# A change to a kernel

A Trainium2 kernel in raw Bass. Each change is traced through the code before it is run; then its result is given, and at the end why.

## The inputs

The reference program's inputs, by name, type and shape:

~~~text
L0_attn_a_x: float32 [4, 256, 256]
L0_attn_a_W_in: float32 [9248, 256]
L0_attn_a_conv_w: float32 [512, 1, 4]
L0_attn_a_conv_b: float32 [512]
L0_attn_a_A_log: float32 [32]
L0_attn_a_D_param: float32 [512]
L0_attn_a_dt_bias: float32 [32]
L0_attn_a_W_out: float32 [256, 512]
L0_attn_b_Wq: float32 [2048, 256]
L0_attn_b_Wk: float32 [2048, 256]
L0_attn_b_Wv: float32 [4096, 256]
L0_attn_b_Wo: float32 [256, 4096]
L0_attn_b_Wq_conv: float32 [2048, 128, 4]
L0_attn_b_bq_conv: float32 [2048]
L0_attn_b_Wk_conv: float32 [2048, 128, 4]
L0_attn_b_bk_conv: float32 [2048]
L0_attn_b_Wg: float32 [16, 256]
L0_attn_b_bg: float32 [16]
L0_attn_b_Wb: float32 [16, 256]
L0_attn_b_bb: float32 [16]
L0_ffn_gate_w: float32 [16, 256]
L0_ffn_sgate_w: float32 [1, 256]
L0_ffn_w13: float32 [16, 352, 256]
L0_ffn_w2: float32 [16, 256, 176]
L0_ffn_shared_gate_up_w: float32 [1408, 256]
L0_ffn_shared_down_w: float32 [256, 704]
~~~

## The kernel

This version passes the check below. Parts that the changes do not touch are left out, as marked.

~~~python
import math
from contextlib import ExitStack
import numpy as np
import concourse.bass as bass
from concourse import mybir
F32 = mybir.dt.float32
I32 = mybir.dt.int32
U32 = mybir.dt.uint32
FR = mybir.dt.float32r
BF16 = mybir.dt.bfloat16
ALU = mybir.AluOpType
ACT = mybir.ActivationFunctionType
AX_X = mybir.AxisListType.X
P = 128
BATCH, SEQ, DM = 4, 256, 256
TOKENS = BATCH * SEQ
KT = DM // P
CHUNK = 512
CHUNKS = TOKENS // CHUNK
# ... lines 20 to 27 left out
A_GROUP = P // A_HD
# ... lines 29 to 50 left out
TILE_PAIRS = TOKENS * TOP_K // P
HALF_E = E_HIDDEN // 2
E_STRIDE = KT * 2 * E_HIDDEN
ROW, ROW_ID, ROW_PR, ROW_NORM = 288, DM, DM + 1, DM + 1 + EXPERTS
DUMMY_ROWS = P
XG, YS, CHAINS, W_GROUPS = 8, 4, 2, 4
GROUP_E = EXPERTS // W_GROUPS
INIT_TILES = 8
RC_J, RC_SLOT, RC_MORE, RC_TILE, RC_W, RC_KEEP, RC_KEEP_EB, RC_AFTER, RC_ONES, RC_IDS = 0, 8, 24, 40, 72, 96, 224, 352, 480, 608
N_RC = RC_IDS
QKW, VOW, CONVW = KT * 2 * P, 2 * B_VT * DM, 2 * B_TAPS * P
TRI = 3 * P
N_CONST = 2 * P
N_APAR = A_TILES * (A_TAPS + 2) + 2
N_BPAR = 2
CHUNK_BLOCKS = CHUNK // P
HALF = SEQ // P
def build_layer(nc, xT, consts, a_vg, a_dt, a_heads, a_wo, a_par, ffn_w, router_w, route_c, moe_up, moe_down, b_qk, b_vo, b_conv,
                b_bg, b_par, out):
    ctx = ExitStack()
    with ctx:
        sems = {}
        def sem(name):
            if name not in sems:
                sems[name] = ctx.enter_context(nc.semaphore(name))
            return sems[name]
        def at_byte(name, offset, shape, dt=F32):
            return nc.alloc_sbuf_tensor_at(name, shape, dt, offset=SB_BASE + offset)
        def pair_at(name, offset, shape):
            n = 4 * math.prod(shape[1:])
            return at_byte(name + "_hi", offset, shape, FR), at_byte(name + "_lo", offset + n, shape, FR)
        x = at_byte("x", 0, [P, BLOCKS, DM])
        xn = pair_at("xn", 8192, [P, KT, TOKENS])
        const = at_byte("const", 24576, [P, N_CONST])
        ident = const[:, 0:P]
        causal = const[:, P:2 * P]
        zero_x = at_byte("zero_x", 25600, [P, CHUNK], BF16)
        zero_w = at_byte("zero_w", 26624, [P, P], BF16)
        warm = at_byte("warm", 26880, [P, 4])
        ps = ctx.enter_context(nc.psum_tensor("ps", [P, 8, CHUNK], F32))
        causal_ps = ps[:, 2, TRI:CHUNK]
        a_rows_d = nc.dram_tensor("a_rows_d", (P, SEQ), F32, kind="Internal").ap()
        b_rows_d = nc.dram_tensor("b_rows_d", (P, SEQ), F32, kind="Internal").ap()
        tokid = at_byte("tokid", 26944, [P, BLOCKS], I32)
        slots_d = [nc.dram_tensor(f"slots_d{f}", (TILES * P, ROW), F32, kind="Internal").ap() for f in range(2)]
        sums_d = [[nc.dram_tensor(f"sums_d{f}{q}", (TOKENS + DUMMY_ROWS, DM), F32, kind="Internal").ap() for q in range(CHAINS)]
                  for f in range(2)]
        Z = 27008
        rows = at_byte("rows", Z, [P, BLOCKS, ROW])
        ln_n = rows[:, :, 0:DM]
        ln_st = at_byte("ln_st", Z + 185024, [P, BLOCKS, 6])
        ln_mv = at_byte("ln_mv", Z + 185216, [P, BLOCKS, 2])
        ln_v = at_byte("ln_v", Z + 185280, [P, BLOCKS])
# ... lines 104 to 110 stand in the diff
        a_vg_raw = at_byte("a_vg_raw", Z + 12288, [P, A_TILES, KT, 2, P])
        a_vg_w = pair_at("a_vg_w", Z + 20480, [P, A_TILES, KT, 2, P])
        a_dt_raw = at_byte("a_dt_raw", Z + 36864, [P, KT, P])
        a_dt_w = pair_at("a_dt_w", Z + 37888, [P, KT, P])
        ys = pair_at("ys", Z + 44032, [P, CHUNK])
        valT = at_byte("valT", Z + 48128, [P, A_TILES, TOKENS])
        gateT = at_byte("gateT", Z + 64512, [P, A_TILES, TOKENS])
        rows_a = at_byte("rows_a", Z + 80896, [P, 3, 2, SEQ])
        aw = pair_at("aw", Z + 87040, [P, A_GROUP, KT, 2, P])
        vpad = at_byte("vpad", Z + 119808, [P, A_TILES, BATCH, PADDED])
        aw_raw = at_byte("aw_raw", Z + 136384, [P, 2, KT, 2, P])
        awo_raw = at_byte("awo_raw", Z + 140480, [P, DM])
        awo = pair_at("awo", Z + 141504, [P, DM])
        yT = at_byte("yT", Z + 143552, [P, CHUNK])
        ncum_a = at_byte("ncum_a", Z + 145600, [P, BLOCKS, 32])
        apar = at_byte("apar", Z + 146624, [P, N_APAR])
        neg_a = at_byte("neg_a", Z + 146752, [P, 1])
        dec_z = at_byte("dec_z", Z + 146784, [P, SEQ])
        dec_e = at_byte("dec_e", Z + 147808, [P, SEQ])
        valz = at_byte("valz", Z + 173408, [P, 2, 2, CHUNK_BLOCKS, QUAD, 2 * A_HD])
        slot_init = at_byte("slot_init", Z + 181888, [P, ROW])
        a_conv_w = apar[:, 0:A_TILES * A_TAPS].rearrange("p (t j) -> p t j", j=A_TAPS)
        a_conv_b = apar[:, A_TILES * A_TAPS:A_TILES * (A_TAPS + 1)]
        a_d = apar[:, A_TILES * (A_TAPS + 1):A_TILES * (A_TAPS + 2)]
        a_log = apar[:, N_APAR - 2:N_APAR - 1]
        a_dt_b = apar[:, N_APAR - 1:N_APAR]
        planes = (at_byte("planes_hi", Z, [P, 2, BATCH, 3, PLANE], FR),
                  at_byte("planes_lo", Z + 38272, [P, 2, BATCH, 3, PLANE], FR))
        e_b = at_byte("e_b", Z + 12672, [P, 2, TRI])
        m_b = at_byte("m_b", Z + 15744, [P, 2, TRI])
        ms_b = pair_at("ms_b", Z + 18816, [P, 2, TRI])
        bg_z = at_byte("bg_z", Z + 12672, [P, 2, SEQ])
        bg_e = at_byte("bg_e", Z + 14720, [P, 2, SEQ])
        bg_cum = at_byte("bg_cum", Z + 16768, [P, SEQ])
        bg_ones = at_byte("bg_ones", Z + 17792, [P, SEQ])
        rows_b = at_byte("rows_b", Z + 24960, [P, CHUNKS, 2, SEQ])
        wsum = [pair_at(f"wsum{p}", Z + 29056 + 4096 * p, [P, 2, B_TAPS // 2, P]) for p in range(2)]
        ncum_b = at_byte("ncum_b", Z + 37248, [P, BLOCKS, 32])
        wbg_raw = at_byte("wbg_raw", Z + 87040, [P, KT, 2, P])
        wbg = pair_at("wbg", Z + 89088, [P, KT, 2, P])
        wqk_raw = at_byte("wqk_raw", Z + 93184, [P, KT, 2, P])
        wqk = pair_at("wqk", Z + 95232, [P, KT, 2, P])
        wvo_raw = at_byte("wvo_raw", Z + 99328, [P, 2, B_VT, DM])
        wvo = pair_at("wvo", Z + 103424, [P, 2, B_VT, DM])
        wconv_raw_all = at_byte("wconv_raw", Z + 111616, [P, CONVW + 2])
        wconv_raw = wconv_raw_all[:, 0:CONVW].rearrange("p (s j m) -> p s j m", s=2, j=B_TAPS)
        wsum_raw = at_byte("wsum_raw", Z + 115744, [P, 2, B_TAPS // 2, P])
        conv_bias = at_byte("conv_bias", Z + 117792, [P, 2, 2])
        bpar = at_byte("bpar", Z + 117824, [P, N_BPAR])
        fold = pair_at("fold", Z + 71424, [P, KT, DM])
        qsum = at_byte("qsum", Z + 75520, [P, CHUNKS, 2, PAIRS])
        q32 = at_byte("q32", Z + 50944, [P, CHUNKS, 2, 2, PAIRS])
        conv_y = at_byte("conv_y", Z + 55040, [P, CHUNKS, 2, PAIRS, 2])
        qf = at_byte("qf", Z + 59136, [P, 2, CHUNK])
        wconv = [pair_at(f"wconv{p}", Z + (63232, 120192)[p], [P, 2, B_TAPS, P]) for p in range(2)]
        vtok = [(at_byte("vtok0_hi", Z + 77568, [P, BLOCKS, DM], FR), at_byte("vtok0_lo", Z + 128384, [P, BLOCKS, DM], FR)),
                pair_at("vtok1", Z + 136576, [P, BLOCKS, DM])]
        qk = [pair_at(f"qk{p}", Z + 152960 + 16384 * p, [P, 2, TOKENS]) for p in range(2)]
        f_s = at_byte("f_s", Z + 9216, [P, CHUNKS, CHUNK])
        f_h = at_byte("f_h", Z + 13312, [P, CHUNKS, CHUNK])
# ... lines 171 to 190 left out
        after = rc[:, RC_AFTER:RC_AFTER + P]
# ... lines 192 to 213 left out
        y_last = pair_at("y_last", Z + 119808, [P, LAST, DM])
        rw = pair_at("rw", Z + 87040, [P, KT, P])
        fgu = pair_at("fgu", Z + 89088, [P, 2, KT, 2, P])
        fd = pair_at("fd", Z + 97280, [P, 2, DM])
        fh = pair_at("fh", Z + 101376, [P, 2, TOKENS])
# ... lines 219 to 223 left out
        def f32(ap):
            return ap.bitcast(F32)
        def mm3(o, w, v, first, last=True):
            nc.tensor.matmul(o, w[0], v[0], start=first, stop=False, skip_group_check=True)
            nc.tensor.matmul(o, w[0], v[1], start=False, stop=False, skip_group_check=True)
            return nc.tensor.matmul(o, w[1], v[0], start=False, stop=last, skip_group_check=True)
        def mm_hi(o, w, v, first):
            nc.tensor.matmul(o, w[0], v[0], start=first, stop=False, skip_group_check=True)
            nc.tensor.matmul(o, w[1], v[0], start=False, stop=False, skip_group_check=True)
        def mm_lo(o, w, v, last):
            return nc.tensor.matmul(o, w[0], v[1], start=False, stop=last, skip_group_check=True)
        def at(t, *idx):
            return tuple(v[idx] for v in t[:2])
        def half_view(ap):
            return ap.rearrange("p (h n) -> p h n", n=P)
        def halves(t):
            return tuple(half_view(v) for v in t[:2])
        def first_m(ap):
            return half_view(ap[:, 0:TRI])[:, 0:3:2, :]
        def cols(c):
            return slice(c * CHUNK, (c + 1) * CHUNK)
# ... lines 245 to 279 left out
        def of_batch_x(b):
            return x[:, HALF * b:HALF * (b + 1), :]
        def halves_of(bank):
            return ps[:, bank, :].rearrange("p (i m) -> p i m", i=HALF)
        def keep_busy(pe, n, bank):
            for _ in range(n):
                nc.tensor.matmul(ps[:, bank, :], zero_w[:], zero_x[:], start=True, stop=True)
        def block_of(c, i):
            return slice(c * CHUNK + i * P, c * CHUNK + (i + 1) * P)
# ... lines 289 to 291 left out
        def norm_hi_act(act, n, c):
            for u in range(2 * c, 2 * c + 2):
                act.wait_ge(sem("ln_turn"), BATCH * n + u + 1)
                nc.scalar.copy(xn[0][:, :, tokens_of(u)], turned(n, u)).then_inc(sem("ln_hi"), 1)
# ... lines 296 to 313 left out
        def norm_rows_dve(dve, n, c):
# ... lines 315 to 323 left out
            for b in blocks:
                nc.vector.tensor_scalar(ln_n[:, b], x[:, b], ln_mv[:, b, 0:1], ln_r[:, b:b + 1],
                                        ALU.subtract, ALU.mult).then_inc(sem("ln_norm"), 1)
        def norm_lo_dve(dve, n, c):
            for u in range(2 * c, 2 * c + 2):
                dve.wait_ge(sem("ln_hi"), BATCH * n + u + 1)
                nc.vector.tensor_tensor(xn[1][:, :, tokens_of(u)], turned(n, u), f32(xn[0][:, :, tokens_of(u)]),
                                        ALU.subtract).then_inc(sem("ln_done"), 1)
        def normed(eng, n, c=CHUNKS - 1):
            eng.wait_ge(sem("ln_done"), BATCH * n + 2 * c + 2)
        def split_hi(dst, src, hi_sem):
            return nc.scalar.copy(dst[0], src).then_inc(sem(hi_sem), 1)
        def split_lo(pool, dst, src, hi_sem, count, done_sem):
            pool.wait_ge(sem(hi_sem), count)
            return nc.gpsimd.tensor_tensor(dst[1], src, f32(dst[0]), ALU.subtract).then_inc(sem(done_sem), 1)
        def a_pe(pe):
            pe.wait_ge(sem("a_pro_w"), 1)
            products = A_PRODUCTS
            for n, (t, s, c) in enumerate(products):
                if n == products.index((-1, 0, 1)):
                    norm_pe(pe, 0, 1)
                if n >= 8:
                    pe.wait_ge(sem("a_pro_read"), n - 7)
                if c == 0 and t >= 0 and s == 0:
                    pe.wait_ge(sem("a_pro_w"), 2 + t)
                if t < 0:
                    pe.wait_ge(sem("ln_hi"), 2 * c + 2)
                    for k in range(KT):
                        mm_hi(ps[:, n, :], at(a_dt_w, slice(None), k), at(xn, slice(None), k, cols(c)), k == 0)
                    normed(pe, 0, c)
                    for k in range(KT):
                        ins = mm_lo(ps[:, n, :], at(a_dt_w, slice(None), k), at(xn, slice(None), k, cols(c)), k == KT - 1)
                else:
                    for k in range(KT):
                        ins = mm3(ps[:, n % 8, :], at(a_vg_w, slice(None), t, k, s), at(xn, slice(None), k, cols(c)),
                                  k == 0, k == KT - 1)
                ins.then_inc(sem("a_pro_done"), 1)
            pe.wait_ge(sem("a_pro_read"), len(products) - 8 + 1)
            pe.wait_ge(sem("decay_dve"), DECAY["a_cum"])
            cum_transpose_pe(dec_e, 2).then_inc(sem("decay_pe"), 1)
            for q in range(LEAD):
                if q < 2:
                    pe.wait_ge(sem("a_pro_read"), len(products) - 1 + q)
                a_project_pe(pe, q)
            a_state_pe(pe, 0)
            a_transpose_pe(pe, 0)
            for p in range(PHASES):
                a_phase_pe(pe, p)
            a_value_pe(pe, ALL_UNITS // QUAD_UNITS - 1)
        LAST_OUT = (3, 5)
        def a_last_pe(pe):
            for m in range(2):
                a_out_pe(pe, PHASES - 1, m, LAST_OUT[m])
        A_PRODUCTS = ([(-1, 0, 0), (0, 0, 0), (-1, 0, 1), (0, 0, 1)]
                      + [(t, 0, c) for t in range(1, A_TILES) for c in range(CHUNKS)]
                      + [(t, 1, c) for t in range(A_TILES) for c in range(CHUNKS)])
        def of_step(k):
            return k // (2 * A_GROUP), k // A_GROUP % 2, k % A_GROUP
        def head_of(k):
            g, c, j = of_step(k)
            return g * A_GROUP + j
        def fill_of(k):
            g, c, j = of_step(k)
            if g == 0 and c == 0:
                return j + FILLED if j + FILLED < A_GROUP else None
            late = k - 2 * A_GROUP * (g - 1 + c) - A_GROUP
            return (g + c) * A_GROUP + FILL_AT.index(late) if late in FILL_AT and g + c < A_TILES else None
        FILL_AT, FILLED = (0, 2, 4, 6, 8, 9, 10, 11), 4
        LEAD = 4
        def a_project_pe(pe, q):
            k, s = q // 2, q % 2
            g, c, j = of_step(k)
# ... lines 396 to 401 stand in the diff
            ins.then_inc(sem("a_p_done"), 1)
        def a_out_pe(pe, p, m, bank):
            if p == PHASES - 1:
                pe.wait_ge(sem("ys_split"), p + 1 + m)
            elif m == 0:
                pe.wait_ge(sem("ys_split"), p + 1)
            if m == 0:
                pe.wait_ge(sem("awo_split"), p // 2 + 1)
            if bank == 3:
                a_misc_free(pe, p, m)
            for i in range(2):
                ins = mm3(ps[:, bank, i * DM:(i + 1) * DM], at(ys, slice(None), slice((2 * m + i) * P, (2 * m + i + 1) * P)),
                          at(awo, slice(None)), i == 0, i == 1)
            ins.then_inc(sem("a_wo_done"), 1)
        def a_misc_free(pe, p, m):
            pe.wait_ge(sem("valz_made"), min(p + 3, PHASES))
            if 2 * p + m > 0:
                pe.wait_ge(sem("x_updated1"), 2 * p + m)
        def a_transpose_pe(pe, p):
            g, c = p // 2, p % 2
            pe.wait_ge(sem("a_val"), g + 1)
            if p >= 3:
                pe.wait_ge(sem("x_updated1"), 2 * (p - 2))
            for i in range(CHUNK_BLOCKS):
                ins = nc.tensor.transpose(ps[:, 3, i * P:(i + 1) * P], valT[:, g, block_of(c, i)], ident)
            ins.then_inc(sem("val_T"), 1)
        def a_state_pe(pe, u):
            k, b = u // 2, u % 2
            p, l0 = k % 3, b * SEQ
# ... lines 431 to 441 stand in the diff
                pe.wait_ge(sem("a_m_done"), QUAD_UNITS * (q + 1) - 1 + b)
                if half == 0 and b == 0:
                    pe.wait_ge(sem("valz_made"), p + 1)
                if half == 0 and p > 0:
                    pe.wait_ge(sem("y_read"), 2 * (p - 1) + b + 1)
                for t in range(QUAD):
                    m = m_a[:, (QUAD_UNITS * q + 2 * t + b) % M_RING]
                    nc.tensor.matmul(half_view(ps[quarter(t), 6 + b, 0:SEQ]), valz[:, p % 2, half, 2 * b, t], first_m(m),
                                     start=half == 0, stop=False, skip_group_check=True)
                for t in range(QUAD):
                    m = m_a[:, (QUAD_UNITS * q + 2 * t + b) % M_RING]
                    ins = nc.tensor.matmul(ps[quarter(t), 6 + b, P:SEQ], valz[:, p % 2, half, 2 * b + 1, t], m[:, P:2 * P],
                                           start=False, stop=half == 1, skip_group_check=True)
                ins.then_inc(sem("a_y_done"), 1)
        def quarter(t):
            return slice(32 * t, 32 * t + 32)
        def a_phase_pe(pe, p):
            for n in range(PHASE_UNITS):
                u = PHASE_UNITS * p + n
                if u > 0:
                    a_state_pe(pe, u)
                if u + LEAD < ALL_UNITS:
                    a_project_pe(pe, u + LEAD)
                if n == T_UNIT and p + 1 < PHASES:
                    a_transpose_pe(pe, p + 1)
                if n in OUT_UNITS and p > 0:
                    a_out_pe(pe, p - 1, OUT_UNITS.index(n), 3)
                if u > QUAD_UNITS and u % QUAD_UNITS == VALUE_UNIT:
                    a_value_pe(pe, u // QUAD_UNITS - 1)
        def a_prepare_act(act):
            act.wait_ge(sem("a_pro_loaded"), 32)
            split_hi(at(a_dt_w, slice(None)), a_dt_raw[:], "a_pro_hi")
            norm_root_act(act, 0, 1)
            for t in range(A_TILES):
                split_hi(at(a_vg_w, slice(None), t), a_vg_raw[:, t], "a_pro_hi")
        def a_prepare_rest_act(act):
            for h in range(2):
                a_fill_act(act, h)
        def a_fill_act(act, h):
            act.wait_ge(sem(f"aw_loaded{h % 2}"), 16 * (h // 2 + 1))
            split_hi(at(aw, slice(None), h % A_GROUP), aw_raw[:, h % 2], "aw_hi")
        def a_act(act):
            act.wait_ge(sem("a_params"), 16)
            act.wait_ge(sem("dve_made"), MADE["vpad"])
            for n, (t, s, c) in enumerate(A_PRODUCTS):
                act.wait_ge(sem("a_pro_done"), n + 1)
                if t < 0:
                    for b in range(2 * c, 2 * c + 2):
                        ins = nc.scalar.activation(dec_z[of_batch(b), :], ps[of_batch(b), n, (b % 2) * SEQ:(b % 2 + 1) * SEQ],
                                                   ACT.Identity, bias=a_dt_b[of_batch(b)])
                elif s == 0:
                    ins = nc.scalar.copy(vpad[:, t, 2 * c:2 * c + 2, A_TAPS - 1:PADDED],
                                         ps[:, n % 8, :].rearrange("p (b l) -> p b l", l=SEQ))
                else:
                    ins = nc.scalar.activation(gateT[:, t, cols(c)], ps[:, n % 8, :], ACT.Silu)
                ins.then_inc(sem("a_pro_read"), 1)
                if (t, s, c) == (0, 0, 1):
                    act.wait_ge(sem("decay_dve"), DECAY["a_abs"])
                    nc.scalar.activation(dec_e[:], dec_e[:], ACT.Exp, scale=-1.0).then_inc(sem("decay_act"), 1)
                    nc.scalar.activation(neg_a[:], a_log, ACT.Exp)
                    act.wait_ge(sem("decay_act"), DECAY["a_exp"])
                    nc.scalar.activation(dec_e[:], dec_e[:], ACT.Ln, bias=1.0).then_inc(sem("decay_act"), 1)
                if s == 1 and c == 1 and t < A_TILES - 1:
                    a_silu_act(act, t)
            for h in range(2, FILLED):
                a_fill_act(act, h)
            act.wait_ge(sem("decay_pe"), DECAY["a_cumT"])
            ncum_act(ncum_a, 2).then_inc(sem("decay_act"), 1)
            a_project_act(act, 0)
            a_silu_act(act, A_TILES - 1)
            a_project_act(act, 1)
            warm_act(act, ACT.Exp)
            act.wait_ge(sem("decay_act"), DECAY["a_ncum"])
            a_project_act(act, 2)
            a_decays_act(act, 0)
            a_project_act(act, 3)
            a_valz_act(act, 0)
            for p in range(PHASES):
                a_phase_act(act, p)
        def a_silu_act(act, t):
            act.wait_ge(sem("a_conv"), t + 1)
            nc.scalar.activation(valT[:, t, :], valT[:, t, :], ACT.Silu, bias=a_conv_b[:, t:t + 1]).then_inc(sem("a_val"), 1)
# ... lines 524 to 530 stand in the diff
            if p >= 2:
                act.wait_ge(sem("a_y_done"), 4 * (p - 1))
            act.wait_ge(sem("val_T"), p + 1)
            nc.scalar.copy(valz_diagonal(p % 2), ps[:, 3, :].rearrange("p (n h d) -> p h n d", h=2, d=A_HD)
                           ).then_inc(sem("valz_made"), 1)
        def a_decays_act(act, u):
            k, b = u // 2, u % 2
            act.wait_ge(sem("a_bounded"), u + 1)
            decays_act(e_a[:, b], rows_a[:, k % 3, b, :], ncum_a, 2 * of_step(k)[1] + b, head_of(k)).then_inc(sem("a_e_done"), 1)
        def a_phase_act(act, p):
            for n in range(PHASE_UNITS):
                u = PHASE_UNITS * p + n
                k, b = u // 2, u % 2
                if u + 1 < ALL_UNITS:
                    a_decays_act(act, u + 1)
                if u + LEAD < ALL_UNITS:
                    a_project_act(act, u + LEAD)
                if n == YS_UNIT and p > 0:
                    a_y_act(act, p - 1)
                if n == T_UNIT + 1 and p + 1 < PHASES:
                    a_valz_act(act, p + 1)
                if b == 1 and fill_of(k) is not None:
                    a_fill_act(act, fill_of(k))
                if n == AWO_UNIT and p % 2 == 0:
                    act.wait_ge(sem("awo_loaded"), 16 * (p // 2) + 16)
                    split_hi(at(awo, slice(None)), awo_raw[:], "awo_hi")
        def a_y_act(act, p):
            act.wait_ge(sem("y_gated"), p + 1)
            split_hi(at(ys, slice(None)), yT[:], "ys_hi")
        def a_split_act(act, p, b):
            act.wait_ge(sem("y_gated"), p + 1 + b)
            split_hi(at(ys, slice(None), tail_half(b)), yT[:, tail_half(b)], "ys_hi")
        def a_y_pool(pool, p):
            split_lo(pool, at(ys, slice(None)), yT[:], "ys_hi", p + 1, "ys_split")
        def valz_diagonal(buf):
            flat = valz[:, buf].rearrange("p h i t m -> p (h i t m)")
            width = 2 * A_HD
            tiles = CHUNK_BLOCKS * QUAD
            return bass.AP(flat.tensor, flat.offset, [list(flat.ap[0]), [tiles * width + A_HD, 2], [width, tiles], [1, A_HD]])
        def a_dve(dve):
            step = stepper(dve)
            dve.wait_ge(sem("a_params"), 16)
            dve.wait_ge(sem("a_pro_read"), 3)
            nc.vector.scalar_tensor_tensor(dec_e[:], dec_z[:], -1.0, dec_z[:], ALU.mult, ALU.max).then_inc(sem("decay_dve"), 1)
            a_conv_dve(dve, step, 0)
            dve.wait_ge(sem("decay_act"), DECAY["a_ln"])
            step(nc.vector.scalar_tensor_tensor(dec_e[:], dec_z[:], 0.0, dec_e[:], ALU.max, ALU.add))
            step(nc.vector.tensor_scalar(dec_z[:], dec_e[:], neg_a[:], -1.0, ALU.mult, ALU.mult))
            nc.vector.tensor_tensor_scan(dec_e[:], yT[:, 0:SEQ], dec_z[:], 0.0, ALU.mult, ALU.add).then_inc(sem("decay_dve"), 1)
            for t in range(1, A_TILES):
                a_conv_dve(dve, step, t)
            dve.wait_ge(sem("decay_act"), DECAY["a_ncum"])
            dve.wait_ge(sem("a_pro_read"), len(A_PRODUCTS))
            step(nc.vector.tensor_copy(causal_ps, causal))
            a_exponents_dve(dve, 0)
            for q in range(LEAD):
                a_project_dve(dve, q)
            for p in range(PHASES):
                a_phase_dve(dve, p)
            norm_stats_dve(dve, 1, 0)
            for b in range(2):
                a_sum_dve(dve, PHASES - 1, b)
            for b in range(2):
                a_gated_dve(dve, PHASES - 1, b)
            for b in range(2):
                a_split_dve(dve, PHASES - 1, b)
            norm_rows_dve(dve, 1, 0)
            for m in range(2):
                a_out_dve(dve, PHASES - 1, m, LAST_OUT[m])
            norm_lo_dve(dve, 1, 0)
        def a_early_dve(dve):
            nc.vector.memset(vpad[:, :, :, 0:A_TAPS - 1], 0.0).then_inc(sem("dve_made"), 1)
            nc.vector.memset(yT[:, 0:SEQ], 1.0).then_inc(sem("dve_made"), 1)
            dve.wait_ge(sem("dve_made"), MADE["early"])
        def a_conv_dve(dve, step, t):
            dve.wait_ge(sem("a_pro_read"), 1 + max(A_PRODUCTS.index((t, 0, c)) for c in range(CHUNKS)))
            v = valT[:, t, :].rearrange("p (b l) -> p b l", l=SEQ)
            step(nc.vector.tensor_scalar(v, vpad[:, t, :, 0:SEQ], a_conv_w[:, t, 0:1], None, ALU.mult))
            for j in range(1, A_TAPS):
                ins = nc.vector.scalar_tensor_tensor(v, vpad[:, t, :, j:j + SEQ], a_conv_w[:, t, j:j + 1], v, ALU.mult, ALU.add)
                if j < A_TAPS - 1:
                    step(ins)
            ins.then_inc(sem("a_conv"), 1)
        def of_batch(b):
            return slice(32 * b, 32 * b + 32)
        def rows_of(rows_d, h, c):
            return rows_d.rearrange("(b h) l -> h b l", b=BATCH)[bass.ds(h, 1), 2 * c:2 * c + 2, :].broadcast_to([P, 2, SEQ])
        def cum_transpose_pe(cum, bank):
            for i in range(2):
                ins = nc.tensor.transpose(ps[:, bank, i * P:(i + 1) * P], cum[:, i * P:(i + 1) * P], ident)
            return ins
        def ncum_act(dst, bank):
            return nc.scalar.mul(dst[:].rearrange("p (b i) h -> p i b h", i=2),
                                 ps[:, bank, 0:2 * P].rearrange("p (i b h) -> p i b h", i=2, h=32), -1.0)
        def a_project_dve(dve, q):
# ... lines 626 to 632 stand in the diff
            nc.vector.tensor_tensor(of_batch_x(2 * c + m), of_batch_x(2 * c + m), halves_of(bank), ALU.add).then_inc(sem("x_updated1"), 1)
        def exponents_dve(e, row, ncum, b, h):
            for d in range(2):
                ins = nc.vector.scalar_tensor_tensor(e[:, d * P:(d + 1) * P], row[:, d * P:(d + 1) * P], ncum[:, 2 * b + d, bass.ds(h, 1)],
                                                     causal_ps, ALU.add, ALU.min)
            return ins
        def decays_act(e, row, ncum, b, h):
            nc.scalar.activation(e[:, 2 * P:TRI], row[:, P:SEQ], ACT.Exp, bias=ncum[:, 2 * b, bass.ds(h, 1)])
            return nc.scalar.activation(e[:, 0:2 * P], e[:, 0:2 * P], ACT.Exp)
        def a_sum_dve(dve, p, b):
            t, l0 = p // 2, p % 2 * CHUNK + b * SEQ
            dve.wait_ge(sem("a_y_done"), 4 * p + 3 + b)
            if p > 0:
                dve.wait_ge(sem("ys_split"), p)
            nc.vector.scalar_tensor_tensor(yT[:, b * SEQ:(b + 1) * SEQ], valT[:, t, l0:l0 + SEQ], a_d[:, t:t + 1],
                                           ps[:, 6 + b, 0:SEQ], ALU.mult, ALU.add).then_inc(sem("y_read"), 1)
        def tail_half(b):
            return slice(b * SEQ, (b + 1) * SEQ)
        def a_gated_dve(dve, p, b):
            half = tail_half(b)
            dve.wait_ge(sem("y_read"), 2 * p + 1 + b)
            nc.vector.tensor_tensor(yT[:, half], yT[:, half], gateT[:, p // 2, cols(p % 2)][:, half], ALU.mult
                                    ).then_inc(sem("y_gated"), 1)
        def a_split_dve(dve, p, b):
            half = tail_half(b)
            dve.wait_ge(sem("ys_hi"), p + 1 + b)
            nc.vector.tensor_tensor(ys[1][:, half], yT[:, half], f32(ys[0][:, half]), ALU.subtract).then_inc(sem("ys_split"), 1)
        def a_gate_pool(pool, p):
            pool.wait_ge(sem("y_read"), 2 * p + 2)
            nc.gpsimd.tensor_tensor(yT[:], yT[:], gateT[:, p // 2, cols(p % 2)], ALU.mult).then_inc(sem("y_gated"), 1)
        def a_exponents_dve(dve, u):
            k, b = u // 2, u % 2
            dve.wait_ge(sem(f"a_rows_loaded{k % 3}"), 16 * (k // 3 + 1))
            if u >= 2:
                dve.wait_ge(sem("a_m_done"), u - 1)
            exponents_dve(e_a[:, b], rows_a[:, k % 3, b, :], ncum_a, 2 * of_step(k)[1] + b, head_of(k)).then_inc(sem("a_bounded"), 1)
        def a_phase_dve(dve, p):
            for n in range(PHASE_UNITS):
                u = PHASE_UNITS * p + n
                k, b = u // 2, u % 2
                if u + 1 < ALL_UNITS:
                    a_exponents_dve(dve, u + 1)
                dve.wait_ge(sem("a_s_done"), u + 1)
                dve.wait_ge(sem("a_e_done"), u + 1)
                if u >= M_RING:
                    dve.wait_ge(sem("a_y_done"), 2 * ((u - M_RING) // QUAD_UNITS) + b + 1)
                nc.vector.tensor_tensor(m_a[:, u % M_RING, :], ps[:, 4 + b, 0:TRI], e_a[:, b, :], ALU.mult).then_inc(sem("a_m_done"), 1)
                if u > 0 and u - 1 + LEAD < ALL_UNITS:
                    a_project_dve(dve, u - 1 + LEAD)
                if p > 0 and n in SUM_UNITS:
                    a_sum_dve(dve, p - 1, SUM_UNITS.index(n))
                if p > 0 and n in OUT_UNITS:
                    a_out_dve(dve, p - 1, OUT_UNITS.index(n), 3)
        def a_pool(pool):
            nc.gpsimd.memset(valz[:], 0.0).then_inc(sem("pool_made"), 1)
            nc.gpsimd.memset(slot_init[:], 0.0).then_inc(sem("pool_made"), 1)
            nc.gpsimd.iota(tokid[:].rearrange("p (c i) -> p c i", c=CHUNKS), [[CHUNK, CHUNKS], [1, CHUNK_BLOCKS]], base=0,
# ... lines 690 to 773 left out
        def f_first_pe(pe, n, f, c):
# ... lines 775 to 790 left out
            mm3(ps[:, c, :], at(fgu, slice(None), 0, 0, 0), at(xn, slice(None), 0, cols(c)), True, False)
            f_turn_logits_pe(pe, f, 1).then_inc(sem("f_route_pe"), 1)
            mm3(ps[:, c, :], at(fgu, slice(None), 0, 1, 0), at(xn, slice(None), 1, cols(c)), False, True)
# ... lines 794 to 799 left out
        def f_pe(pe, n, f):
# ... lines 801 to 803 left out
            nc.tensor.matmul(ps[:, COUNT_BANK, COUNTS], ones, sofar[:, :, BLOCKS - 1], start=True, stop=True,
                             skip_group_check=True).then_inc(sem("f_route_pe"), 1)
            nc.tensor.matmul(ps[:, ROUTE_BANK, RANKS], after, mask, start=True, stop=False, skip_group_check=True)
            nc.tensor.matmul(ps[:, ROUTE_BANK, RANKS], ones, sofar[:].rearrange("p e b -> p b e"), start=False, stop=True,
                             skip_group_check=True).then_inc(sem("f_route_pe"), 1)
# ... lines 809 to 818 left out
        def f_up_part_pe(pe, p, c, s):
            for k in range(KT):
                ins = mm3(ps[:, 2 * s + c, :], at(fgu, slice(None), p, k, s), at(xn, slice(None), k, cols(c)), k == 0, k == KT - 1)
# ... lines 822 to 831 left out
        def f_down_pe(pe, f, i, chunks=range(CHUNKS), p=None):
            p, only = (i % 2, i) if p is None else (p, None)
            d_split(pe, f, i)
            for c in chunks:
                pe.wait_ge(sem("f_h_split"), HIDDENS * f + 2 * i + c + 1)
                for t in range(CHUNK_BLOCKS):
                    ins = mm3(ps[:, 4 + 2 * c + t // 2, t % 2 * DM:(t % 2 + 1) * DM], at(fh, slice(None), p, block_of(c, t)),
# ... lines 839 to 860 left out
        def e_last_pe(pe, f, i):
            pe.wait_ge(sem("e_last_dve"), (CHUNKS + 1) * LAST * f + CHUNKS * LAST + i + 1)
            for b in range(BLOCKS):
                for part in range(2):
                    ins = nc.tensor.matmul(ps[:, b // 2, b % 2 * DM:(b % 2 + 1) * DM], to_token[i][:, b], y_last[part][:, i],
                                           start=i == 0 and part == 0 and b % 2 == 0, stop=i == LAST - 1 and part == 1,
                                           skip_group_check=True)
# ... lines 868 to 886 left out
        def e_up_pe(pe, f, t, at_w):
# ... lines 888 to 892 left out
            for k in range(KT):
                ins = nc.tensor.matmul(ps[:, 2 + t % 2, 0:2 * E_HIDDEN], e_xT[:, t % 2, k],
                                       weights_of(w13, t, at_w, k * 2 * E_HIDDEN, 2 * E_HIDDEN),
                                       start=k == 0, stop=k == KT - 1, skip_group_check=True)
# ... lines 897 to 907 left out
        def e_down_pe(pe, f, t, at_w):
# ... lines 909 to 913 left out
            for j in range(2):
                ins = nc.tensor.matmul(ps[:, 6 + t % 2, 0:DM], e_hT[0:HALF_E, t % 2, j],
                                       weights_of(w2[0:HALF_E], t, at_w, j * DM, DM),
                                       start=j == 0, stop=j == 1, skip_group_check=True)
# ... lines 918 to 961 left out
        def e_xT_act(act, f, t):
# ... lines 963 to 965 left out
            nc.scalar.copy(e_xT[:, t % 2], ps[:, t % 2, 0:KT * P].rearrange("p (k m) -> p k m", k=KT)).then_inc(sem("e_xT"), 1)
# ... lines 967 to 971 left out
        def e_y_act(act, f, t):
            act.wait_ge(sem("e_down"), TILES * f + t + 1)
            if t >= POOLED:
                nc.scalar.copy(y_last[0][:, t - POOLED], ps[:, 6 + t % 2, 0:DM]).then_inc(sem("e_y"), 1)
# ... lines 976 to 978 left out
            nc.scalar.copy(e_y[:, t % YS], ps[:, 6 + t % 2, 0:DM]).then_inc(sem("e_y"), 1)
# ... lines 980 to 983 left out
        def f_lgT_act(act, f, c):
            act.wait_ge(sem("f_logits"), CHUNKS * f + c + 1)
            nc.scalar.copy(lgT[0:LOGITS, cols(c)], ps[0:LOGITS, 4 + c, :]).then_inc(sem("f_lgT"), 1)
# ... lines 987 to 1039 left out
        def f_split_gu_dve(dve, f, i):
            dve.wait_ge(sem("f_gu_hi"), S_TILES * f + i + 1)
            nc.vector.tensor_tensor(fgu[1][:, i % 2], raw_gu(i % 2), f32(fgu[0][:, i % 2]), ALU.subtract
                                    ).then_inc(sem("f_gu_split_dve"), 1)
        def f_split_d_dve(dve, f, i):
            dve.wait_ge(sem("f_d_hi"), S_TILES * f + i + 1)
            nc.vector.tensor_tensor(fd[1][:, i % 2], raw_d(i % 2), f32(fd[0][:, i % 2]), ALU.subtract
# ... lines 1047 to 1108 left out
        def y_last_dve(dve, f, t):
            i = t - POOLED
            dve.wait_ge(sem("e_y"), TILES * f + t + 1)
            nc.vector.tensor_tensor(y_last[1][:, i], ps[:, 6 + t % 2, 0:DM], f32(y_last[0][:, i]), ALU.subtract
# ... lines 1113 to 1137 left out
        def f_last_dve(dve, n, f, i, c):
            dve.wait_ge(sem(f"sum{i}_loaded{c}"), 16 * (f + 1))
            for b in range(2 * c, 2 * c + 2):
                ins = nc.vector.tensor_tensor(of_batch_x(b), of_batch_x(b), sums[:, ENDED[i], HALF * b:HALF * (b + 1)], ALU.add)
# ... lines 1142 to 1147 left out
        def f_choose_dve(dve, f, lg, step):
# ... lines 1149 to 1156 left out
            nc.vector.tensor_tensor(pr[:], logits, most, ALU.subtract).then_inc(sem("f_route_dve"), 1)
# ... lines 1158 to 1169 left out
        def f_slots_dve(dve, f, step):
# ... lines 1171 to 1177 left out
            step(nc.vector.tensor_tensor(more_at[:], more_end[:], more[:], ALU.subtract))
# ... lines 1179 to 1207 left out
        def f_lo_dve(dve, f, i, c):
            dve.wait_ge(sem("f_h_hi"), HIDDENS * f + 2 * i + c + 1)
            nc.vector.tensor_tensor(fh[1][:, i % 2, cols(c)], f_h[:, c], f32(fh[0][:, i % 2, cols(c)]),
                                    ALU.subtract).then_inc(sem("f_h_split"), 1)
# ... lines 1212 to 1215 left out
        def f_sp(sp, n, f):
# ... lines 1217 to 1242 left out
            for i, q in enumerate(ENDED):
                added(sp, f, POOLED - CHAINS + i)
                for c in range(CHUNKS):
                    sp.dma_start(sums[:, q, c * CHUNK_BLOCKS:(c + 1) * CHUNK_BLOCKS],
                                 sums_d[f][q][c * CHUNK:(c + 1) * CHUNK, :].rearrange("(p b) m -> p b m", p=P)
# ... lines 1248 to 1286 left out
        def b_make_pe(pe, h, p, parts):
            for part in parts:
                if part == "fold":
# ... lines 1290 to 1293 left out
                    for k in range(KT):
                        for d in range(B_VT):
                            ins = mm3(o[:, k * DM:(k + 1) * DM], at(wvo, slice(None), 0, d, slice(k * P, (k + 1) * P)),
                                      at(wvo, slice(None), 1, d), k == 0 and d == 0, k == KT - 1 and d == B_VT - 1)
                    ins.then_inc(sem("b_fold_done"), 1)
                elif part in ("qk0", "qk1"):
# ... lines 1300 to 1302 left out
                    for c in range(CHUNKS):
                        o = b_bank(pe, h, 2 * s + c)
                        for k in range(KT):
                            ins = mm3(o, at(wqk, slice(None), k, s), at(xn, slice(None), k, cols(c)), k == 0, k == KT - 1)
                        ins.then_inc(sem("b_proj_done"), 1)
                elif part == "values":
                    pe.wait_ge(sem("fold_split"), h + 1)
                    for i in range(BLOCKS // 2):
                        o = b_bank(pe, h, 4 + i)
                        for t in range(2):
                            tok = slice((2 * i + t) * P, (2 * i + t + 1) * P)
                            for k in range(KT):
                                ins = mm3(o[:, t * DM:(t + 1) * DM], at(xn, slice(None), k, tok), at(fold, slice(None), k),
# ... lines 1316 to 1338 left out
        def b_conv_pe(p, s, c):
# ... lines 1340 to 1342 left out
            for j in range(2):
                mm3(a, at(wconv[p], slice(None), s, 2 * j), inputs(1, j, PAIRS + 2), j == 0, j == 1)
            for j in range(2):
                mm3(b, at(wconv[p], slice(None), s, 2 * j + 1), inputs(0, 1 + j, PAIRS), j == 0, False)
            for j in range(2):
                ins = mm3(cc, at(wsum[p], slice(None), s, j), inputs(2, 1 + j, PAIRS), False, j == 1)
            return ins
        def b_score_pe(pe, h, p, b, last):
            l0, u = b * SEQ, b % 2
# ... lines 1352 to 1358 left out
            mm3(first_m(s), at(qk[p], slice(None), 1, slice(l0, l0 + P)), halves(at(qk[p], slice(None), 0, slice(l0, l0 + SEQ))), True, False)
            mm3(s[:, P:2 * P], at(qk[p], slice(None), 1, slice(l0 + P, l0 + SEQ)),
                at(qk[p], slice(None), 0, slice(l0 + P, l0 + SEQ)), False).then_inc(sem("b_s_done"), 1)
        def b_value_pe(pe, h, p, b, last):
# ... lines 1363 to 1372 left out
            mm3(o[:, 0:DM], at(ms, slice(None), slice(0, P)), v0, True, False)
            mm3(o[:, DM:], at(ms, slice(None), slice(2 * P, TRI)), v0, False, False)
            mm3(o[:, DM:], at(ms, slice(None), slice(P, 2 * P)), v1, False).then_inc(sem("b_o_done"), 1)
# ... lines 1376 to 1432 left out
        def b_make_act(act, h, p, parts, score=None):
            for part in parts:
                if part == "fold":
                    act.wait_ge(sem("b_fold_done"), h + 1)
                    nc.scalar.copy(fold[0][:], ps[:, FOLD_BANK, :].rearrange("p (k m) -> p k m", k=KT)).then_inc(sem("fold_hi"), 1)
                elif part in ("qk0", "qk1"):
                    s = int(part[-1])
                    for c in range(CHUNKS):
# ... lines 1441 to 1444 left out
                        nc.scalar.copy(q32[:, c], ps[:, (1 + c) % 2, :].rearrange("p (b t r) -> p b r t", r=2, t=PAIRS)
                                       ).then_inc(sem("q_read"), 1)
                    for c in range(CHUNKS):
                        n = 4 * h + 2 * s + c
                        act.wait_ge(sem("q_read"), n + 1)
                        nc.scalar.copy(planes[0][:, s, 2 * c:2 * c + 2, 0:2, 2:2 + PAIRS], q32[:, c]).then_inc(sem("qpad_hi"), 1)
# ... lines 1451 to 1453 left out
                        nc.scalar.copy(planes[0][:, s, 2 * c:2 * c + 2, 2, 2:2 + PAIRS], qsum[:, c]).then_inc(sem("qsum_hi"), 1)
# ... lines 1455 to 1473 left out
        def b_values_act(act, h, p, i):
            act.wait_ge(sem("b_v_done"), 4 * h + i + 1)
            nc.scalar.copy(vtok[p][0][:, 2 * i:2 * i + 2], b_slot(h, 4 + i).rearrange("p (t v) -> p t v", t=2)
                           ).then_inc(sem("v_hi"), 1)
        def b_weights_act(act, name, h, p):
            act.wait_ge(sem(f"{name}_loaded"), 16 * h + 16)
            if name == "wconv":
                nc.scalar.copy(conv_bias[:, p], wconv_raw_all[:, CONVW:])
# ... lines 1482 to 1527 left out
        def b_dve(dve):
# ... lines 1529 to 1549 left out
            step(nc.vector.scalar_tensor_tensor(bg_z[:], bg_z[:], 0.0, bg_e[:], ALU.min, ALU.subtract))
# ... lines 1551 to 1562 left out
        def b_make_dve(dve, h, p, parts, score=None):
            for part in parts:
                if part == "fold":
                    dve.wait_ge(sem("fold_hi"), h + 1)
                    nc.vector.tensor_tensor(fold[1][:], ps[:, FOLD_BANK, :].rearrange("p (k m) -> p k m", k=KT), f32(fold[0][:]),
                                            ALU.subtract).then_inc(sem("fold_split"), 1)
                elif part in ("qk0", "qk1"):
                    s = int(part[-1])
                    for c in range(CHUNKS):
# ... lines 1572 to 1580 left out
                        nc.vector.tensor_tensor(planes[1][at_], q32[:, c], f32(planes[0][at_]), ALU.subtract).then_inc(sem("qpad_split"), 1)
# ... lines 1582 to 1584 left out
                else:
                    s = int(part[-1])
                    for c in range(CHUNKS):
# ... lines 1588 to 1595 left out
                        nc.vector.tensor_tensor(y[:, :, :, 1], cc, y[:, :, :, 0], ALU.subtract).then_inc(sem("b_conv_c"), 1)
                        dve.wait_ge(sem("b_conv_c"), 2 * n + 2)
                        nc.vector.tensor_tensor(y[:, :, :, 0], y[:, :, :, 0], a[:, :, 0:PAIRS], ALU.add)
                        nc.vector.tensor_tensor(y[:, :, :, 1], y[:, :, :, 1], a[:, :, 1:1 + PAIRS], ALU.subtract).then_inc(sem("b_conv_y"), 1)
        def b_values_dve(dve, h, p, i):
            dve.wait_ge(sem("v_hi"), 4 * h + i + 1)
            at_ = (slice(None), slice(2 * i, 2 * i + 2))
            nc.vector.tensor_tensor(vtok[p][1][at_], b_slot(h, 4 + i).rearrange("p (t v) -> p t v", t=2),
                                    f32(vtok[p][0][at_]), ALU.subtract).then_inc(sem("v_split"), 1)
# ... lines 1605 to 1658 left out
        def b_prepare_dve(dve, part):
            if part == 0:
                dve.wait_ge(sem("wbg_hi"), 1)
                nc.vector.tensor_tensor(wbg[1][:], wbg_raw[:], f32(wbg[0][:]), ALU.subtract).then_inc(sem("b_bg_w"), 1)
            elif part == 1:
                dve.wait_ge(sem("wqk_hi"), 1)
                nc.vector.tensor_tensor(wqk[1][:], wqk_raw[:], f32(wqk[0][:]), ALU.subtract).then_inc(sem("wqk_split"), 1)
# ... lines 1666 to 1752 left out
        def _(sp):
# ... lines 1754 to 1760 left out
            for b in range(BATCH):
                sp.wait_ge(sem("x_summed"), BATCH + b + 1)
                sp.dma_start(out[:, HALF * b:HALF * (b + 1)], of_batch_x(b)).then_inc(sem("stored"), 16)
# ... lines 1764 to 1953 left out
~~~

## The check

Each version is built for the chip and then run in the instruction-level simulator with its race detector on. The run must end, and the outputs must be finite and agree with the reference within bounds. A version can fail by a data race, a semaphore race, a deadlock, NaN or inf, wrong values, a read of memory that it has not written, or a refusal by the build. The simulator fills memory that was never written with NaN and refuses most reads of bytes that still belong to an earlier tile.

## Change 1, to the kernel above

~~~diff
--- before.py
+++ after.py
@@ -104,7 +104,8 @@
         ln_s = at_byte("ln_s", Z + 185312, [P, BLOCKS])
         ln_r = at_byte("ln_r", Z + 185344, [P, BLOCKS])
         ln_t = at_byte("ln_t", Z + 185376, [P, BLOCKS])
-        bmat = [pair_at(f"bmat{p}", Z + 4096 * p, [P, CHUNK]) for p in range(3)]
+        bmat = [pair_at(f"bmat{p}", Z + 4096 * p, [P, 2, P]) for p in range(3)]
+        late = [at_byte(f"late{p}", Z + 4096 * p + 2048, [P, 2, 2, P]) for p in range(3)]
         cmat = [pair_at(f"cmat{p}", Z + 12288 + 4096 * p, [P, CHUNK]) for p in range(3)]
         e_a = at_byte("e_a", Z + 24576, [P, 2, TRI])
         m_a = at_byte("m_a", Z + 148832, [P, M_RING, TRI])
@@ -396,6 +397,7 @@
             if s == 0:
                 pe.wait_ge(sem("aw_split"), head_of(k) + 1)
             if q >= 2:
+                pe.wait_ge(sem("bc_late"), q - 1)
                 pe.wait_ge(sem("bc_split"), q - 1)
             for kt in range(KT):
                 ins = mm3(ps[:, s, :], at(aw, slice(None), j, kt, s), at(xn, slice(None), kt, cols(c)), kt == 0, kt == KT - 1)
@@ -431,11 +433,12 @@
             if u >= 2:
                 pe.wait_ge(sem("a_m_done"), u - 1)
             if b == 0:
+                pe.wait_ge(sem("bc_late"), 2 * k + 2)
                 pe.wait_ge(sem("bc_split"), 2 * k + 2)
             s = ps[:, 4 + b, :]
-            mm3(first_m(s), at(bmat[p], slice(None), slice(l0, l0 + P)), halves(at(cmat[p], slice(None), slice(l0, l0 + SEQ))), True, False)
-            mm3(s[:, P:2 * P], at(bmat[p], slice(None), slice(l0 + P, l0 + SEQ)),
-                at(cmat[p], slice(None), slice(l0 + P, l0 + SEQ)), False).then_inc(sem("a_s_done"), 1)
+            mm3(first_m(s), at(bmat[p], slice(None), b), halves(at(cmat[p], slice(None), slice(l0, l0 + SEQ))), True, False)
+            nc.tensor.matmul(s[:, P:2 * P], late[p][:, 0, b], late[p][:, 1, b], start=False, stop=True,
+                             skip_group_check=True).then_inc(sem("a_s_done"), 1)
         def a_value_pe(pe, q):
             p, half = q // 2, q % 2
             for b in range(2):
@@ -524,7 +527,13 @@
         def a_project_act(act, q):
             k, s = q // 2, q % 2
             act.wait_ge(sem("a_p_done"), q + 1)
-            nc.scalar.copy((bmat, cmat)[s][k % 3][0][:], ps[:, s, :]).then_inc(sem("bc_hi"), 1)
+            if s == 0:
+                nc.scalar.copy(bmat[k % 3][0][:], block_half(s, 0)).then_inc(sem("bc_hi"), 1)
+            else:
+                nc.scalar.copy(cmat[k % 3][0][:], ps[:, s, :]).then_inc(sem("bc_hi"), 1)
+            nc.scalar.copy(late[k % 3][:, s], block_half(s, 1)).then_inc(sem("bc_late"), 1)
+        def block_half(bank, i):
+            return ps[:, bank, :].rearrange("p (b i m) -> p i b m", i=HALF, m=P)[:, i]
         def a_valz_act(act, p):
             if p == 0:
                 act.wait_ge(sem("pool_made"), POOL_MADE["valz_zero"])
@@ -626,7 +635,8 @@
             k, s = q // 2, q % 2
             m = (bmat, cmat)[s][k % 3]
             dve.wait_ge(sem("bc_hi"), q + 1)
-            nc.vector.tensor_tensor(m[1][:], ps[:, s, :], f32(m[0][:]), ALU.subtract).then_inc(sem("bc_split"), 1)
+            nc.vector.tensor_tensor(m[1][:], block_half(s, 0) if s == 0 else ps[:, s, :], f32(m[0][:]), ALU.subtract
+                                    ).then_inc(sem("bc_split"), 1)
         def a_out_dve(dve, p, m, bank):
             c = p % 2
             dve.wait_ge(sem("a_wo_done"), 2 * p + m + 1)
~~~

### Trace

1. The hunks, in order.
 - Allocation: `bmat[p]` shrinks from [P, 512] to [P, 2, P] hi and lo. New fp32 `late[p]`, [P, 2, 2, P], sits at Z + 4096p + 2048.
 - `a_project_pe`: a new wait on `bc_late` >= q - 1, for q >= 2.
 - `a_state_pe`: a new wait on `bc_late` >= 2k + 2. The first product reads `bmat[p]` at index b. The second is one fp32 matmul from `late[p]` into bank 4+b, columns 128 to 255.
 - `a_project_act`: the hi copy takes half of bank 0 for s = 0 and the whole of bank 1 for s = 1. A second copy of bank s into `late` increments `bc_late`. `block_half` is new.
 - `a_project_dve`: the lo subtraction takes half of bank 0 for s = 0, the whole of bank 1 for s = 1.

2. Does the new layout overlap? `pair_at` with shape [P, 2, P] gives n = 4 * 256 = 1024 bytes, so hi is at 4096p and lo at 4096p + 1024, ending at 4096p + 2048. `late[p]` has 2 * 2 * 128 * 4 = 2048 bytes and ends at 4096(p + 1). For p = 2 that is 12288, where `cmat` begins. The region is exactly the old one, with no growth.

3. Are the indices right? In `block_half`, HALF = 256 // 128 = 2, so a bank's 512 columns split as (b i m) = 2 * 2 * 128. Index i = 0 gives columns 0-127 and 256-383, and i = 1 gives 128-255 and 384-511. For b = 1, l0 = 256; the old stationary operand was columns 256-383, and `bmat[..., 1]` now holds those. The old second product used columns 384-511 of both operands, which are `late[:, 0, 1]` and `late[:, 1, 1]`. Both sides of each copy are [P, 2, P]. The values agree with the old ones.

4. Is the single fp32 matmul legal, and does it land correctly? Both operands are fp32 in SBUF, [128, 128], and the output is fp32 in PSUM. The preceding `mm3` on `first_m(s)` has start=True on its first matmul, covering columns 0-127 and 256-383. The Trainium skill's PSUM page states that such a matmul clears the bits of the whole bank over the written quadrants. Columns 128-255 are therefore clear, and the start=False matmul overwrites them once. No partial sum is lost, and an fp32 product in place of the three split products carries no precision loss that would trouble the bounds.

5. Are `late`'s bytes written before they are read? For k = 0, ACT runs q = 0 and q = 1, writing `late[0][:, 0]` and `late[0][:, 1]`, after which `bc_late` is 2. `a_state_pe` at u = 0 waits for 2 * 0 + 2 = 2. At k = 5 it waits for 12, which is reached after q = 11. For u odd no wait is repeated, but the wait at b = 0 already covers both batches of the chunk. The reads are covered.

6. Can `late` be overwritten while in use? At unit u, PE issues the state of u and then project u + 4, whose k is u//2 + 2. Its slot was last used by k = u//2 - 1, whose state matmuls precede it in PE order. ACT writes only after `a_p_done` reaches q + 1, and the skill says matmuls complete in program order. At u = 2, project 6 (k = 3, slot 0) follows states 0 and 1. That reuse is closed.

7. Can PE overwrite the projection bank under a reader? Project q = 2 writes bank 0 after `bc_late` >= 1 and `bc_split` >= 1, so ACT's second copy and DVE's subtraction of q = 0 are both over. In the middle, q = 9 waits for 8 on each, which covers q = 0 to 7. The increments come from one engine each, one per q, in order, so no wait can be met by a wrong increment. For the last project the same form holds. PE against either reader is safe.

8. Is there a cycle in the new waits? `bc_late` comes from ACT right after the hi copy and needs no more than `a_p_done`, so it adds nothing that PE, waiting on it, must supply first. LEAD = 4 initial projections on PE match ACT's q = 0 to 3, which run with only `a_silu_act`, `a_decays_act(0)` and others between. No new cycle shows.

9. Next, ACT's neighbours against DVE. For q = 0, ACT issues the hi copy of bank 0 with `then_inc(sem("bc_hi"), 1)`, then immediately `nc.scalar.copy(late[k % 3][:, s], block_half(s, 1)).then_inc(sem("bc_late"), 1)`. DVE has `dve.wait_ge(sem("bc_hi"), q + 1)`, then a subtraction whose first input is `block_half(s, 0)` or `ps[:, s, :]`. Question: what orders DVE's read of bank s against ACT's second read of bank s? DVE's wait is met at completion of the first copy. It has no wait on `bc_late`, and ACT has none on `bc_split` between the two copies.

10. Could that pair be harmless, being two reads? For s = 0 the columns are disjoint (halves 0 and 1 of bank 0); for s = 1 DVE reads all of bank 1 while ACT reads its second halves. The skill's PSUM page states that two engines touching one bank and quadrant at once raise a collision error, ScalarE-read with VectorE-read included, even at disjoint columns, and that colliding readers mostly get wrong data. Both instructions span all 128 partitions, so every quadrant is shared. Before the change, `bc_hi` came from ACT's only read of that bank, so it separated the two engines.

11. Is the overlap real in time? The late copy is queued right behind the hi copy, and moves 256 elements per partition, some hundreds of nanoseconds by the ScalarE timing. DVE is released by the hi copy's completion, which is about when the late copy is running. For q = 0, DVE may arrive late because it first runs `a_exponents_dve(0)`, but nothing orders it. The pattern recurs for every q; in the steady phase DVE arrives at `a_project_dve(u - 1 + LEAD)` with only that semaphore in the way. No line closes it.

12. Remaining place: later overlays of `late`'s bytes, such as `rows`. DVE's `norm_rows_dve(1, 0)` follows waits on `a_y_done`, behind the last state matmuls on PE, which themselves waited on `bc_late`. ACT's writes are thereby ordered before it.

13. Weighing: layout, indices, accumulation bits, reuse and liveness all close. The unordered ScalarE and VectorE reads of banks 0 and 1 remain, from the first projection on. Forecast: a PSUM bank conflict between `a_project_act`'s second copy and `a_project_dve`'s subtraction is reported. The residual doubt is whether two reads count for the detector.

Verdict before the run: it fails with a data race (chance of passing: 17 in 100).

### Result

The version failed with a data race.

~~~text
PsumBankConflict: PSUM bank conflict (core 0): DVE READ(ps) and the earlier Activation READ(ps) both use PSUM bank 0, partitions 0-31, and nothing orders them: the earlier instruction is Activation instruction #45 and engine DVE is only synchronized with Activation instructions through #44.
Prior Instruction I-1883 : ACT TensorCopy out=[dt.float32@late0_70_set:[[512, 128], [1, 256]]] in=[dt.float32@ps_set+128:[[4096, 128], [256, 2], [1, 128]]]  update:S[bc_late]++1
Current Instruction I-4381 : DVE TensorTensor wait:S[bc_hi]>=1 out=[dt.float32r@bmat0_lo_65_set:[[256, 128], [1, 256]]] in=[dt.float32@ps_set:[[4096, 128], [256, 2], [1, 128]], dt.float32@bmat0_hi_64_set:[[256, 128], [1, 256]]] op=AluOpType.subtract  update:S[bc_split]++1
~~~

## Trying a fix

Steps 9 to 11 found this: I-1883, Activation #45, is the `late0` copy reading bank 0, and I-4381 is DVE's subtraction for q = 0, released at `bc_hi` >= 1, hence synchronized only through #44. DVE must also wait for `bc_late` >= q + 1.

~~~diff
--- before.py
+++ after.py
@@ -636,4 +636,5 @@
             m = (bmat, cmat)[s][k % 3]
             dve.wait_ge(sem("bc_hi"), q + 1)
+            dve.wait_ge(sem("bc_late"), q + 1)
             nc.vector.tensor_tensor(m[1][:], block_half(s, 0) if s == 0 else ps[:, s, :], f32(m[0][:]), ALU.subtract
                                     ).then_inc(sem("bc_split"), 1)
~~~

ACT increments `bc_late` once per q, so count q + 1 puts both reads of bank s before DVE's subtraction, for either bank. ACT waits for nothing between its two copies, so no cycle is added. PE still waits for `bc_split` before rewriting the bank, and no space is used. The doubt is a fault hidden so far, in the fp32 product or the reuse of `late`; both appear sound, so passing is likely. Chance of passing: 90 in 100.

The patched version passed the check.

The pass confirms that one wait orders DVE's subtraction behind both copies; the patched version was not run on a chip. It cures the fault and keeps the whole change. The lo subtraction gives up its overlap with the copy into `late`, which the shared bank forbids anyway. "DVE must also wait" names one way: any order, either way round, between the copy into `late` and the subtraction settles this conflict. The two PE waits on `bc_late` are now implied by `bc_split`, but stay.

## Why change 1 failed

The rule that decides the case stands in the message and in the PSUM page of the Trainium skill: accesses by two engines to one bank and quadrant must be ordered, reads included. Before the change `bc_hi` gave that order, since it marked the end of ACT's one read of the bank.

A run on a chip would go wrong if the reads overlap: the skill reports `PSUM_COLLISION` and mostly wrong data for ScalarE-read against VectorE-read.

The trace in hindsight. The forecast was right. Steps 9 and 10 decided it, and the message settles step 13's doubt "whether two reads count for the detector": they do.

Step 3's "Both sides of each copy are [P, 2, P]" holds only for the copies through `block_half`; the copy into `cmat` is [P, 512] on both sides, which does no harm.

Step 8 rested on a partial look at the ACT order, and step 12 takes the later overlays only through `rows`; part of the code for the other overlays and their writers is left out. The patched version's pass shows no fault in either place.

To carry over. When a second PSUM access is added on one engine after the instruction whose semaphore releases another engine's access to the same bank and quadrant, check that something orders the added access against the other engine's, either way round; reads on different engines conflict even at disjoint columns.
